# A change to a kernel

A Trainium2 kernel in raw Bass. Each change is traced through the code before it is run; then its result is given, and at the end why.

## The inputs

From the reference program:

~~~python
kernel_name = 'mk_macaron_d1_jaxref_r4_77af8a'
~~~

The reference program's inputs, by name, type and shape:

~~~text
L0_attn_hidden_states: float32 [8, 512, 256]
L0_attn_Wq: float32 [256, 256]
L0_attn_bq: float32 [256]
L0_attn_Wk: float32 [256, 256]
L0_attn_bk: float32 [256]
L0_attn_Wv: float32 [256, 256]
L0_attn_bv: float32 [256]
L0_attn_Wo: float32 [256, 256]
L0_attn_bo: float32 [256]
L0_attn_pos_bias: float32 [16, 128, 128]
L0_ffn_macro_w: float32 [256, 4]
L0_ffn_micro_w: float32 [4, 256, 2]
L0_ffn_gate_w: float32 [8, 256, 512]
L0_ffn_up_w: float32 [8, 256, 512]
L0_ffn_down_w: float32 [8, 512, 256]
~~~

## The kernel

This version passes the check below. Parts that the changes do not touch are left out, as marked.

~~~python
import concourse.bass as bass
from concourse import mybir
from contextlib import ExitStack
F32 = mybir.dt.float32
I32 = mybir.dt.int32
F16 = mybir.dt.float16
ALU = mybir.AluOpType
ACT = mybir.ActivationFunctionType
AX = mybir.AxisListType
P = 128
B, S, D = 8, 512, 256
T = B * S
NT = T // P
TB = S // P
DC = D // P
F = 512
FC = F // P
G, E = 4, 2
NEXP = G * E
NS = NT + G - 1
NR = G + NEXP
C_W, C_MEAN, C_RSTD, C_TOK, RW = D, D + 2, D + 3, D + 4, D + 5
CAP = T + P
SPARE = G * CAP
H, HD = 16, 16
W, STRIDE = 128, 64
NWIN = (S - W) // STRIDE + 1
HQ = 4
NQ = H // HQ
UNITS = NWIN * NQ
HS = 2 * HD
NB = 4
HC = P // HD
# ... lines 34 to 42 left out
H_SCALE = 2.0 ** 15 / (X_SCALE * W_SCALE * (2 * D) ** 2)
WMIN = 1e-12
EXPONENT = 0x7F800000
SCALE_STEPS = 7
LOOK = (3, 4)
SPLIT = (5, 6, 7)
OPEN = 1
NORM_STEPS, ROUTE_STEPS, TABLE_STEPS = 3, 21, 18
# ... lines 51 to 57 stand in the diff
        def sb(name, shape, dt=F32):
            return ctx.enter_context(nc.sbuf_tensor(name, shape, dt))
        def sem(name):
            return ctx.enter_context(nc.semaphore(name))
        sorted_rows = nc.dram_tensor("sorted_rows", [SPARE + P, RW], F32, kind="Internal").ap()
        saved = nc.dram_tensor("saved", [NGU, P, 2 * CH], F16, kind="Internal").ap()
        mid = nc.dram_tensor("mid", [T + (G + 1) * P, D], F32, kind="Internal").ap()
# ... lines 65 to 75 left out
        km = big[:, 0:H * S].rearrange("p (h s) -> p h s", h=H)
# ... lines 77 to 85 left out
        pads = sb("pads", [P, G + 1, RW])
        pads_i = pads[:].bitcast(I32)
        wr = sb("wr", [P, DC, NR])
# ... lines 89 to 95 left out
        xa = sb("xa", [P, TB, D])
        xnt = sb("xnt", [P, DC, S])
        ex = sb("ex", [P, TB, NR])
        sg = sb("sg", [P, TB, NR])
# ... lines 100 to 108 left out
        place = sb("place", [P, TB, G])
# ... lines 110 to 120 left out
        xn = sb("xn", [P, D])
# ... lines 122 to 133 left out
        yt = sb("yt", [P, D])
# ... lines 135 to 147 left out
        nbias = part(H, W)
        wq_s, wk_s, wv_s = part(DC, D), part(DC, D), part(DC, D)
        wo_s = part(DC, D)
        bv_s = part(D)
        bo_s = part(D)
        xb = part(TB, D)
        kt = part(DC, S)
        sbias = part(NB, HQ, W)
        prob = w_all[:, NMAT * CH:(NMAT + AHEAD) * CH].rearrange("p (u h k) -> p u h k", u=NB, h=HQ)
        qt = (part(DC, S), sb("qt1", [P, DC, S])[:])
        va = (part(NWIN, H, HS), sb("va1", [P, NWIN, H, HS])[:])
        pt_s = part(2, HQ * W)
        nmax = part(NB, HQ)
        rsum = part(2, H)
        rinv = part(H)
        rexp = part(H, HD)
        vsum = part(DC * W)
        qkb = part(3, DC)
        inv_count = part(NWIN)
# ... lines 167 to 174 stand in the diff
        wr_loaded, w_loaded, w_reloaded = sem("wr_loaded"), sem("w_loaded"), sem("w_reloaded")
        norm_step, var_ready, rstd_ready = sem("norm_step"), sem("var_ready"), sem("rstd_ready")
        xa_ready, xnt_psum, xnt_ready = sem("xa_ready"), sem("xnt_psum"), sem("xnt_ready")
        logits_done, ex_ready, route_step = sem("logits_done"), sem("ex_ready"), sem("route_step")
        oh_ready, rank_done, pos_ready = sem("oh_ready"), sem("rank_done"), sem("pos_ready")
        scattered = [sem("scattered1"), sem("scattered2")]
        totals_done, table_step, tables_ready, pads_scattered = (sem("totals_done"), sem("table_step"),
                                                                 sem("tables_ready"), sem("pads_scattered"))
# ... lines 183 to 194 left out
        proj_done, k_ready, q_ready, v_ready = sem("proj_done"), sem("k_ready"), sem("q_ready"), sem("v_ready")
        km_loaded = [sem("km_loaded0"), sem("km_loaded1")]
        s_done, sb_ready, p_ready = sem("s_done"), sem("sb_ready"), sem("p_ready")
        pt_psum, pt_ready, pv_done = sem("pt_psum"), sem("pt_ready"), sem("pv_done")
        rinv_ready, rexp_ready, rb_done, vsum_ready, ct_ready = (
            sem("rinv_ready"), sem("rexp_ready"), sem("rb_done"), sem("vsum_ready"), sem("ct_ready"))
        va_shifted, res_biased = sem("va_shifted"), sem("res_biased")
# ... lines 202 to 204 left out
        def prep_use(b):
            return b * 2 + (B - 2) if type(b) is not int or b > 1 else B + b
        def route_use(b):
            return b * 2 + (B + 3) if type(b) is not int or b < B - 2 else 2 * B + b
        def flat(v):
            return v.rearrange("p a d -> p (a d)")
        SIDE = {0: ("stats0",), 1: ("stats1",), 3: ("norm0",), 4: ("norm1",), 5: ("o0",), 6: ("o1", "add0"),
# ... lines 212 to 219 stand in the diff
        def steps(u, first_, last):
            return [s for s in SIDE.get(u, ()) if not (last if s in PREP else first_)]
        def ahead(b, u, last):
            if u + 2 < UNITS:
                return b, u + 2
            return None if last else (b + 1, u + 2 - UNITS)
# ... lines 226 to 240 left out
        def _(sp):
            for s in km_loaded:
                sp.sem_inc(s, OPEN)
            def load_x(r, par):
                sp.dma_start(rows_in(r, tiles)[:, :, 0:D], x_in[bass.ds(r, 1)].rearrange("a (t p) d -> p (a t) d", p=P)
# ... lines 246 to 254 left out
                    sp.wait_ge(x_loaded[par], i * 16)
                    load_x(i * 2 + par, par)
            for e in range(NEXP):
                for k, w, chunks in ((2 * e, gate_w, DC), (2 * e + 1, up_w, DC), (NGU + e, down_w, FC)):
                    sp.dma_start(w32(k).rearrange("p (c n) -> p c n", c=chunks),
# ... lines 260 to 269 stand in the diff
                    at_ = tile_start[0:1, bass.ds(j, 1)] if type(j) is not int else tile_start[0:1, j:j + 1]
                    row = sp.value_load(at_, min_val=0, max_val=SPARE)
                    dst = tiles[:, j, :] if type(j) is int else flat(tiles[:, bass.ds(j, 1), :])
                    sp.dma_start(dst, sorted_rows[bass.ds(row, P), :]).then_inc(xs_loaded, 16)
                def load_after(j):
                    sp.wait_ge(xs_loaded, (j + t0) * 16)
                    load(j)
                load(0)
                if n == 0:
                    sp.wait_ge(w_low, NMAT)
                    with sp.Fori(1, NGU + 1) as j:
                        load_after(j)
                        k = j - 1
                        sp.dma_start(saved[bass.ds(k, 1)].rearrange("a p n -> p (a n)"),
                                     w16[:, bass.ds(k * (2 * CH), 2 * CH)]).then_inc(w_saved, 16)
                with sp.Fori(1 if n else NGU + 1, NS) as j:
                    load_after(j)
            ffn(0)
# ... lines 288 to 298 left out
            def rows_of(b):
                if type(b) is int:
                    return mid[b * S:(b + 1) * S, :].rearrange("(t p) d -> p t d", p=P)
                return mid[bass.ds(b * S, S), :].rearrange("(t p) d -> p t d", p=P)
            def load_batch(b):
# ... lines 304 to 322 stand in the diff
                if not last:
                    sp.wait_ge(k_ready, b * DC + 2 * DC)
# ... lines 325 to 335 stand in the diff
            two_by_two(sp, batch)
            sp.wait_ge(stage_free, B - 1 + OPEN)
            sp.dma_start(stage[:, :, 0:D], rows_of(B - 1)).then_inc(res_loaded, 16)
            sp.wait_ge(res_ready, B * TB + OPEN)
            per = NGU // G
# ... lines 341 to 343 left out
            ffn(1)
            sp.wait_ge(y_scattered, 16 * NS * 2)
        @block.gpsimd
        def _(pool):
            for v, c in ((ident, 0.0), (tri, 1.0), (ones, 1.0), (mhalf, -0.5), (pads, 0.0), (seen, 0.0)):
# ... lines 349 to 362 left out
            pool.iota(pads_i[:, :, C_TOK], pattern=[[P, G + 1]], base=T, channel_multiplier=1).then_inc(const_made, 1)
# ... lines 364 to 366 left out
            def scatter(r, k, rows, place_no, counted):
                pool.wait_ge(rstd_ready, k + 1)
                pool.wait_ge(pos_ready, r + 1)
# ... lines 370 to 373 left out
            def scatter_pads(n):
                pool.wait_ge(tables_ready, n + 1)
                for g in range(G):
                    pool.indirect_dma_start(sorted_rows, bass.IndirectOffsetOnAxis(ap=pad_pos[:, g:g + 1], axis=0),
                                            pads[:, g, :], None).then_inc(pads_scattered, 16)
            def ffn(n, dst):
                def put(j):
                    pool.wait_ge(y_ready, j + (n * NS + 1) + OPEN)
                    pool.sem_inc(scatter_open, 1)
                    pool.indirect_dma_start(dst, bass.IndirectOffsetOnAxis(ap=yidx[:, 0:1], axis=0),
                                            yt[:], None).then_inc(y_scattered, 16)
                    pool.wait_ge(y_scattered, (j + (n * NS + 1)) * 16)
                    pool.sem_inc(y_free, 1)
                with pool.Fori(0, NS) as j:
                    put(j)
            pool.sem_inc(y_free, OPEN)
            pool.sem_inc(stage_free, OPEN)
            power(0, ln_t[:, 5, :], rows_in(0, tiles)[:, :, C_RSTD])
            for r in range(B):
                if r < B - 1:
# ... lines 394 to 399 stand in the diff
                pool.memset(v, 0.0).then_inc(apads_made, 1)
            pool.memset(km[:], 0.0).then_inc(apads_made, 1)
            last_block = S // STRIDE - 1
            over = [(1 if k in (0, last_block) else 2) + (1 if k >= last_block - 1 else 0) for k in range(last_block + 1)]
            for n in range(NWIN):
                for half in range(2):
                    pool.wait_ge(*((icount_made, 2 * n + half) if n or half else (apads_made, 3)))
                    pool.memset(inv_count[half * STRIDE:(half + 1) * STRIDE, n:n + 1],
                                (2.0 if n == NWIN - 1 else 1.0) / over[n + half]).then_inc(icount_made, 1)
            pool.wait_ge(icount_made, 2 * NWIN)
            power(prep_use(0), ln_t[:, 5, :], ln_t[:, 4, :])
            pool.wait_ge(aw_loaded, 16 * ATTN_LOADS)
            def accumulate(b, par, n):
                pool.wait_ge(ct_ready, b * NWIN + (n + 1))
                pool.wait_ge(acc_done if n else ctx_zero, b * NWIN + n if n else b + 1)
                win = ctxt[par][:, :, n * STRIDE:n * STRIDE + W]
                pool.tensor_tensor(win, win, ct[:, (par + n) % 2], ALU.add).then_inc(acc_done, 1)
            def bias_residual(b):
                pool.wait_ge(res_loaded, (b + 1) * 16)
                pool.tensor_tensor(stage[:, :, 0:D], stage[:, :, 0:D],
                                   bo_s.unsqueeze(1).to_broadcast([P, TB, D]), ALU.add).then_inc(res_biased, 1)
            def batch(b, par, first_, last):
                if not last:
                    power(prep_use(b + 1), ln_t[:, 5, :], ln_t[:, 4, :])
                if not first_:
                    pool.wait_ge(o_done, (b - 1) * TB + OPEN)
                    pool.sem_inc(batch_open, 1)
                pool.memset(ctxt[par][:], 0.0).then_inc(ctx_zero, 1)
                if not first_:
                    bias_residual(b - 1)
                    accumulate(b - 1, 1 - par, NWIN - 1)
                for n in range(NWIN - 1):
                    accumulate(b, par, n)
                    if n == 1 and not first_:
                        power(route_use(b - 1), ln_t[:, 5, :], stage[:, :, C_RSTD])
                    if n == 4 and not first_:
                        scatter(b + (B - 1), route_use(b - 1), stage, B, scattered[1])
# ... lines 437 to 440 left out
            accumulate(B - 1, 1, NWIN - 1)
            bias_residual(B - 1)
            power(route_use(B - 1), ln_t[:, 5, :], stage[:, :, C_RSTD])
            scatter(2 * B - 1, route_use(B - 1), stage, B, scattered[1])
            scatter_pads(1)
            ffn(1, out)
        @block.scalar
        def _(act):
# ... lines 449 to 453 left out
            def copy_xnt(k, dst=xnt):
                for c in range(DC):
                    act.wait_ge(xnt_psum, k * DC + (c + 1 + OPEN))
                    nc.scalar.copy(dst[:, c, :], bank[6 + c][:]).then_inc(xnt_ready, 1)
            def exp_logits(r, lg):
                act.wait_ge(logits_done, r + 1)
                nc.scalar.activation(ex[:], lg[:, 0:TB * NR].rearrange("p (t r) -> p t r", r=NR),
                                     ACT.Exp, scale=-1.0).then_inc(ex_ready, 1)
            def ffn(n):
                t0 = n * NS
                def silu(j, e, first_=False):
                    act.wait_ge(gu_done, j * E + (t0 * E + e + 1))
                    if not first_:
                        act.wait_ge(h_ready, j * E + (t0 * E + e - 1))
                    nc.scalar.activation(sl[:, e], bank[2 * e][:], ACT.Silu, scale=back[:, 0:1]).then_inc(silu_done, 1)
                def high_xt(j):
                    act.wait_ge(xt_psum, j + (t0 + 1) + OPEN)
                    nc.scalar.activation(xt[:, 0], bank[7][:, 0:D].rearrange("p (c t) -> p c t", c=DC), ACT.Copy,
                                         scale=X_SCALE).then_inc(xt_high, 1)
                def high_ht(j, e):
                    act.wait_ge(ht_psum, j * E + (t0 * E + e + 1))
                    nc.scalar.copy(ht[:, e, 0], bank[4 + e][:]).then_inc(ht_high, 1)
                nc.scalar.preload_act_table(ACT.Silu)
                high_xt(0)
                silu(0, 0, True)
                high_xt(1)
                silu(0, 1, True)
                high_ht(0, 0)
                with act.Fori(1, NS - 1) as j:
                    silu(j, 0)
                    high_ht(j - 1, 1)
                    high_xt(j + 1)
                    silu(j, 1)
                    high_ht(j, 0)
                j = NS - 1
                silu(j, 0)
                high_ht(j - 1, 1)
                silu(j, 1)
                high_ht(j, 0)
                high_ht(j, 1)
            nc.scalar.preload_act_table(ACT.Exp)
            copy_xnt(0)
            with act.Fori(0, SPLIT[0]) as r:
                exp_logits(r, bank[2])
                copy_xnt(r + 1)
            act.wait_ge(scales_ready, 1)
            for r in SPLIT:
# ... lines 501 to 503 left out
                exp_logits(r, bank[2])
# ... lines 505 to 507 left out
                    high(k)
            ffn(0)
            nc.scalar.preload_act_table(ACT.Exp)
            act.wait_ge(aw_loaded, 16 * ATTN_LOADS)
            nc.scalar.mul(qkb[:, 2, :], qkb[:, 0, :], -1.0 / HD ** 0.5).then_inc(qb_ready, 1)
            act.wait_ge(qb_ready, 1)
# ... lines 514 to 530 stand in the diff
                    act.wait_ge(sb_ready, b * UNITS + (u + 1))
                    if u >= NB or not first_:
                        act.wait_ge(pt_psum, b * UNITS + (u - NB + 1))
                    for h in range(HQ):
                        a = nc.scalar.activation(prob[:, u % NB, h], sbias[:, u % NB, h], ACT.Exp,
# ... lines 536 to 551 stand in the diff
                            copy_k(b + 1, int(s[-1]))
                        if s in ("copy_q0", "copy_q1"):
                            copy_q(b + 1, 1 - par, int(s[-1]))
            copy_xnt(prep_use(0))
            copy_k(0, 0)
            copy_k(0, 1)
# ... lines 558 to 566 stand in the diff
            for s in (xnt_psum, xt_psum, s_done, o_done):
                pe.sem_inc(s, OPEN)
            def transpose(dst, src):
                return nc.tensor.transpose(dst, src, ident[:])
            def turn_batch(k):
                pe.wait_ge(xa_ready, k * TB + TB)
# ... lines 573 to 576 left out
            def logits(r, k, lg, src=xnt):
                pe.wait_ge(xnt_ready, k * DC + DC)
                for t in range(TB):
                    for c in range(DC):
                        mm = nc.tensor.matmul(lg[:, t * NR:(t + 1) * NR], src[:, c, t * P:(t + 1) * P], wr[:, c, :],
                                              start=(c == 0), stop=(c == DC - 1))
                mm.then_inc(logits_done, 1)
            def rank(r, rk):
                pe.wait_ge(oh_ready, r + 1)
                nc.tensor.matmul(rk[:, 0:TB * G], tri[:], oh[:].rearrange("p t g -> p (t g)"), start=True, stop=False)
                nc.tensor.matmul(rk[:, 0:TB * G], ones[:], seen[:, 0:TB].rearrange("p t g -> p (t g)"),
                                 start=False, stop=True).then_inc(rank_done, 1)
            def ffn(n, tot):
# ... lines 590 to 599 left out
                def gate_up(j, g, e, first_=False):
# ... lines 601 to 603 left out
                    for w in range(2):
                        for i, (hx, hw, c) in enumerate(parts(DC)):
                            mm = nc.tensor.matmul(bank[2 * e + w][:], xt[:, hx, c, :],
                                                  flat(gu16[:, bass.ds(g * E + e, 1), w, hw, c, :]),
                                                  start=(i == 0), stop=(i == 3 * DC - 1))
                    mm.then_inc(gu_done, 1)
                def th(j, e):
                    pe.wait_ge(h_ready, j * E + (t0 * E + e + 1))
                    pe.wait_ge(ht_ready, j * E + (t0 * E + e - 1) + OPEN)
# ... lines 613 to 615 left out
                def down(j, g, e):
                    pe.wait_ge(ht_ready, j * E + (t0 * E + e + 1) + OPEN)
                    if e == 0:
                        pe.wait_ge(y_ready, j + t0 + OPEN)
                    for i, (hh, hw, f) in enumerate(parts(FC)):
                        mm = nc.tensor.matmul(bank[6][:, 0:D], ht[:, e, hh, f * P:(f + 1) * P],
                                              flat(d16[:, bass.ds(g * E + e, 1), hw, f, :]),
                                              start=(e == 0 and i == 0), stop=(e == E - 1 and i == 3 * FC - 1))
                    if e == E - 1:
                        mm.then_inc(d_done, 1)
# ... lines 626 to 662 left out
            with pe.Fori(0, SPLIT[0]) as r:
                logits(r, r, bank[2])
                turn_batch(r + 1)
                rank(r, bank[3])
# ... lines 667 to 670 left out
            with pe.Fori(SPLIT[0], B - 1) as r:
                logits(r, r, bank[2])
                turn_batch(r + 1)
                rank(r, bank[3])
            logits(B - 1, B - 1, bank[2])
            rank(B - 1, bank[3])
            ffn(0, bank[2])
            pe.wait_ge(aw_loaded, 16 * ATTN_LOADS)
            pe.wait_ge(apads_made, 3)
            def project(b, m, c, w):
                mm = nc.tensor.matmul(bank[6 + m][:], w[:, c, m * P:(m + 1) * P], xnt[:, c, :],
                                      start=(c == 0), stop=(c == DC - 1))
                if c == DC - 1:
                    mm.then_inc(proj_done, 1)
            def project_v(b, t):
                if t < 2:
                    pe.wait_ge(q_ready, b * DC + (t + 1))
                else:
                    pe.wait_ge(v_ready, b * TB + (t - 1))
                for c in range(DC):
                    mm = nc.tensor.matmul(bank[6 + t % 2][:, 0:D], xnt[:, c, t * P:(t + 1) * P], wv_s[:, c, :],
                                          start=(c == 0), stop=(c == DC - 1))
                mm.then_inc(proj_done, 1)
            def project_out(b, par, t, ready=None):
                if t == 0:
                    pe.wait_ge(acc_done, (b + 1) * NWIN)
                if ready:
                    pe.wait_ge(*ready)
                if t >= 2:
                    pe.wait_ge(res_ready, b * TB + (t - 1) + OPEN)
                for c in range(DC):
                    mm = nc.tensor.matmul(bank[6 + t % 2][:, 0:D], ctxt[par][:, c, t * P:(t + 1) * P], wo_s[:, c, :],
                                          start=(c == 0), stop=(c == DC - 1))
                mm.then_inc(o_done, 1)
# ... lines 705 to 714 stand in the diff
                                 qt[par][:, q * HQ // HC, n * STRIDE:n * STRIDE + W],
                                 km[:, q * HQ:(q + 1) * HQ, n * STRIDE:n * STRIDE + W],
                                 start=True, stop=True).then_inc(s_done, 1)
            def turn(b, u, early):
                pe.wait_ge(p_ready, b * UNITS + (u + 1))
                if not early:
                    pe.wait_ge(pt_ready, b * UNITS + (u - 1))
                for h in range(HQ):
                    tr = transpose(bank[2 + u % 2][:, h * W:(h + 1) * W], prob[:, u % NB, h])
                tr.then_inc(pt_psum, 1)
            def values(b, par, u, first_):
                n, q = divmod(u, NQ)
                if u == 0:
# ... lines 728 to 748 stand in the diff
            def batch(b, par, first_, last):
                for u in range(UNITS):
                    if ahead(b, u, last):
                        b2, u2 = ahead(b, u, last)
                        scores(b2, par if u2 > u else 1 - par, u2, False)
                    turn(b, u, first_ and u < 2)
                    if u:
# ... lines 756 to 766 stand in the diff
                                pe.wait_ge(res_ready, b * TB + OPEN)
                            turn_batch(prep_use(b + 1))
                        if s[0] == "k":
                            m, c = int(s[1]), int(s[2])
                            if m == 0 and c == 0:
                                pe.wait_ge(xnt_ready, prep_use(b + 1) * DC + DC)
                            project(b + 1, m, c, wk_s)
                        if s[0] == "q":
# ... lines 775 to 784 stand in the diff
                            project_out(b - 1, 1 - par, t, (v_ready, b * TB + (TB - 1 + t)) if t < 2 else None)
                        if s == "turn_route":
                            pe.wait_ge(res_ready, b * TB + OPEN)
                            if not last:
# ... lines 789 to 797 stand in the diff
                for c in range(DC):
                    project(0, m, c, wk_s)
            for m in range(DC):
                pe.wait_ge(k_ready, m + 1)
                for c in range(DC):
                    project(0, m, c, wq_s)
            for t in range(TB):
                project_v(0, t)
            pe.wait_ge(v_ready, TB)
            scores(0, 0, 0, True)
# ... lines 808 to 820 stand in the diff
            for s in (ht_ready, y_ready, res_ready):
                dve.sem_inc(s, OPEN)
            class Chain:
                def __init__(self, name, start):
                    self.name, self.start, self.n = name, start, 0
                def __call__(self, ins):
                    self.n += 1
# ... lines 828 to 836 left out
            def norm_stats(k, src, mean):
                step = Chain(norm_step, k * NORM_STEPS)
                for t in range(TB):
                    if t == TB // 2:
                        yield
                    i = nc.vector.bn_stats(stats[:, t, :], src[:, t, 0:D])
# ... lines 843 to 849 left out
                step(nc.vector.tensor_scalar(v, v, 1.0 / D, LN_EPS, ALU.mult, ALU.add))
                assert step.n == NORM_STEPS
                nc.vector.tensor_tensor(var, v, dd, ALU.add).then_inc(var_ready, 1)
            def normalise(k, src, mean, rstd, half=None):
                dve.wait_ge(rstd_ready, k + 1)
                dve.wait_ge(xnt_psum, k * DC + OPEN)
                for t in range(TB) if half is None else range(half * TB // 2, (half + 1) * TB // 2):
                    nc.vector.tensor_scalar(xa[:, t, :], src[:, t, 0:D], mean[:, t:t + 1], rstd[:, t:t + 1],
                                            ALU.subtract, ALU.mult).then_inc(xa_ready, 1)
# ... lines 859 to 862 left out
            def norm_route(k, st, half=None):
                normalise(k, st, st[:, :, C_MEAN], st[:, :, C_RSTD], half)
            def choose(r, rows):
                step = Chain(route_step, r * ROUTE_STEPS)
                dve.wait_ge(ex_ready, r + 1)
# ... lines 868 to 894 left out
            def find_place(r, place_no, rk, step):
                dve.wait_ge(rank_done, r + 1)
                step(nc.vector.tensor_tensor(place[:], rk[:, 0:TB * G].rearrange("p (t g) -> p t g", g=G),
                                             bc(gcap[:], 1, [P, TB, G]), ALU.add))
                step(nc.vector.tensor_tensor(place[:], place[:], oh[:], ALU.mult))
                step(nc.vector.tensor_reduce(posf[:], place[:], AX.X, ALU.add))
                assert step.n == ROUTE_STEPS - 1, step.n
                dst = pos[:, place_no] if type(place_no) is int else flat(pos[:, bass.ds(place_no, 1)])
                step(nc.vector.tensor_copy(dst, posf[:]))
                dve.sem_inc(pos_ready, 1)
            def tables(n, tot):
                step = Chain(table_step, n * TABLE_STEPS)
                dve.wait_ge(totals_done, n + 1)
                step(nc.vector.tensor_scalar(tot_i[:, 0], tot[:, 0:G], float(P - 1), None, ALU.add))
                step(nc.vector.tensor_single_scalar(tot_i[:, 1], tot_i[:, 0], 7, ALU.arith_shift_right))
                nc.vector.memset(base[:, 0:1], 0.0)
                nc.vector.scalar_tensor_tensor(out=padf[:], in0=tot[:, 0:G], scalar=part_no[:], in1=gcap[:],
                                               op0=ALU.add, op1=ALU.add)
                step(nc.vector.tensor_copy(need[:], tot_i[:, 1]))
                nc.vector.tensor_copy(pad_pos[:], padf[:])
                nc.vector.tensor_scalar(jump[:], need[:], -float(P), float(CAP), ALU.mult, ALU.add)
                for g in range(G):
                    step(nc.vector.tensor_tensor(base[:, g + 1:g + 2], base[:, g:g + 1], need[:, g:g + 1], ALU.add))
                grp, row, a, c = (tt[:, i, :] for i in range(4))
                nc.vector.tensor_scalar(grp, tile_no[:], base[:, 1:2], None, ALU.is_ge)
                step(nc.vector.tensor_scalar(row, tile_no[:], float(P), None, ALU.mult))
                for g in range(1, G):
                    if g > 1:
                        nc.vector.tensor_scalar(a, tile_no[:], base[:, g:g + 1], None, ALU.is_ge)
                    step(nc.vector.tensor_scalar(c, tile_no[:], base[:, g:g + 1], jump[:, g - 1:g], ALU.is_ge, ALU.mult))
                    if g > 1:
                        nc.vector.tensor_tensor(grp, grp, a, ALU.add)
                    step(nc.vector.tensor_tensor(row, row, c, ALU.add))
                nc.vector.tensor_scalar(a, tile_no[:], base[:, G:G + 1], None, ALU.is_ge)
                step(nc.vector.tensor_scalar(c, row, -1.0, float(SPARE), ALU.mult, ALU.add))
                step(nc.vector.tensor_tensor(c, c, a, ALU.mult))
                step(nc.vector.tensor_tensor(row, row, c, ALU.add))
                nc.vector.tensor_copy(tile_group[:], grp)
                nc.vector.memset(seen[:, TB], 0.0)
                step(nc.vector.tensor_copy(tile_start[:], row))
                assert step.n == TABLE_STEPS, step.n
                dve.sem_inc(tables_ready, 1)
            def ffn(n):
# ... lines 938 to 942 left out
                def norm_tile(j):
                    dve.wait_ge(xs_loaded, (j + (t0 + 1)) * 16)
                    dve.wait_ge(xt_psum, j + t0 + OPEN)
                    nc.vector.tensor_scalar(xn[:], of_tile(tiles, j, 0, D), of_tile(tiles, j, C_MEAN, C_MEAN + 1),
# ... lines 947 to 960 left out
                def low_xt(j):
                    dve.wait_ge(xt_high, j + (t0 + 1))
                    nc.vector.scalar_tensor_tensor(out=xt[:, 1], in0=bank[7][:, 0:D].rearrange("p (c t) -> p c t", c=DC),
# ... lines 964 to 968 left out
                def finish(j):
                    dve.wait_ge(d_done, j + (t0 + 1))
                    dve.wait_ge(y_free, j + t0 + OPEN)
                    nc.vector.tensor_copy(yidx[:], of_tile(tiles_i, j, C_TOK, C_TOK + 1))
                    nc.vector.scalar_tensor_tensor(out=yt[:], in0=bank[6][:, 0:D], scalar=back[:, 2:3], in1=of_tile(tiles, j, 0, D),
# ... lines 974 to 1030 left out
            def route(r, x_count, between=None):
# ... lines 1032 to 1042 left out
                find_place(r, r, bank[3], step)
# ... lines 1044 to 1053 left out
            tables(0, bank[2])
            ffn(0)
            dve.wait_ge(xb_loaded, 16)
            whole(norm_stats(prep_use(0), xb, mean_b[:]))
            normalise(prep_use(0), xb, mean_b[:], ln_t[:, 4, :])
# ... lines 1059 to 1061 left out
            dve.wait_ge(icount_made, 2 * NWIN)
            def copy_v(b, par, t):
                def pairs(v):
                    return v.rearrange("p (a e i) -> p a e i", e=2, i=HD)
                dve.wait_ge(proj_done, b * NPROJ + (2 * DC + t + 1))
                dst = va[par][:, 2 * t].rearrange("p (a b) (f i) -> p a (b f) i", b=2, i=HD)[:, :, 0:4:3, :]
                nc.vector.tensor_tensor(dst, pairs(bank[6 + t % 2][:, 0:D]), pairs(bv_s), ALU.add).then_inc(v_ready, 1)
            def biased(b, u, early=False):
                dve.wait_ge(s_done, b * UNITS + (u + 1) + OPEN)
# ... lines 1071 to 1073 left out
                for h in range(HQ):
                    i = nc.vector.tensor_tensor_reduce(out=sbias[:, u % NB, h], in0=bank[u % 2][:, h * W:(h + 1) * W],
                                                       in1=nbias[:, (u % NQ) * HQ + h], scale=1.0, scalar=BIG,
# ... lines 1077 to 1083 left out
            def inverse(b, par, n, early=False):
                dve.wait_ge(p_ready, b * UNITS + (n + 1) * NQ)
                nc.vector.reciprocal(rinv, rsum[:, (par + n) % 2]).then_inc(rinv_ready, 1)
                dve.wait_ge(rinv_ready, b * NWIN + (n + 1))
                if not early:
                    dve.wait_ge(rb_done, b * NWIN + n)
                nc.vector.tensor_scalar(rexp[:], bc(rinv, 2, [P, H, HD]), inv_count[:, n:n + 1], None,
                                        ALU.mult).then_inc(rexp_ready, 1)
            def weigh(b, par, n, early=False):
                dve.wait_ge(rb_done, b * NWIN + (n + 1))
# ... lines 1094 to 1100 stand in the diff
                dve.wait_ge(o_done, b * TB + (t + 1) + OPEN)
                nc.vector.tensor_tensor(stage[:, t, 0:D], bank[6 + t % 2][:, 0:D], stage[:, t, 0:D],
                                        ALU.add).then_inc(res_ready, 1)
            def batch(b, par, first_, last):
                step = None
                for u in range(UNITS):
                    if ahead(b, u, last):
                        b2, u2 = ahead(b, u, last)
                        biased(b2, u2, first_ and 2 <= u2 < NB)
                    copy_pt(b, u, first_ and u < 2)
                    n = u // NQ - 1
                    if u % NQ == 0:
                        if n >= 0:
# ... lines 1114 to 1120 stand in the diff
                            weigh(b - 1, 1 - par, NWIN - 1)
                    for s in steps(u, first_, last):
                        if s == "stats0":
                            dve.wait_ge(xb_loaded, (b + 2) * 16)
                            norm = norm_stats(prep_use(b + 1), xb, mean_b[:])
                            next(norm)
                        if s == "r_stats0":
                            dve.wait_ge(res_ready, b * TB + OPEN)
                            r_norm = stats_route(route_use(b - 1), stage, stage_i, (b - 1) * TB)
# ... lines 1130 to 1134 left out
                        if s in ("norm0", "norm1"):
                            normalise(prep_use(b + 1), xb, mean_b[:], ln_t[:, 4, :], int(s[-1]))
                        if s in ("r_norm0", "r_norm1"):
                            norm_route(route_use(b - 1), stage, int(s[-1]))
                        if s in ("copy_v0", "copy_v1", "copy_v2", "copy_v3"):
                            copy_v(b + 1, 1 - par, int(s[-1]))
                        if s in ("add0", "add1", "add2", "add3"):
                            add_residual(b - 1, int(s[-1]))
                        if s == "choose0":
                            parts = choose(b + (B - 1), stage)
# ... lines 1145 to 1151 stand in the diff
            biased(0, 1, True)
            two_by_two(dve, batch)
            inverse(B - 1, 1, NWIN - 1)
            weigh(B - 1, 1, NWIN - 1)
            for t in range(TB):
                add_residual(B - 1, t)
            dve.wait_ge(res_ready, B * TB + OPEN)
# ... lines 1159 to 1165 stand in the diff
        'L0_attn_Wo', 'L0_attn_bo', 'L0_attn_pos_bias', 'L0_ffn_macro_w', 'L0_ffn_micro_w', 'L0_ffn_gate_w',
        'L0_ffn_up_w', 'L0_ffn_down_w']
def kernel(**inputs):
    import numpy as _np
    import concourse.bacc as _bacc
    from concourse import mybir as _mybir
    from concourse.bass_utils import run_bass_kernel_spmd as _run
# ... lines 1173 to 1178 left out
    args.append(nc.dram_tensor("out_0", (T + (G + 1) * P, D), F32, kind="ExternalOutput").ap())
    macaron_kernel(nc, *args)
    r = _run(nc, [arrays], core_ids=[0])
    return r.results[0]["out_0"][:T].reshape(B, S, D)
~~~

## The check

Each version is built for the chip and then run in the instruction-level simulator with its race detector on. The run must end, and the outputs must be finite and agree with the reference within bounds. A version can fail by a data race, a semaphore race, a deadlock, NaN or inf, wrong values, a read of memory that it has not written, or a refusal by the build. The simulator fills memory that was never written with NaN and refuses most reads of bytes that still belong to an earlier tile.

## Change 1, to the kernel above

~~~diff
--- before.py
+++ after.py
@@ -51,7 +51,7 @@
 CONSTS = 6 + 2 * G + 3 + 3
 NPROJ = 2 * DC + TB
 ATTN_LOADS = 9
-SHIFTS = NWIN - 1
+SHIFTS = 2
 def macaron_kernel(nc, x_in, Wq, bq, Wk, bk, Wv, bv, Wo, bo, pos_bias, macro_w, micro_w, gate_w, up_w, down_w, out):
     ctx = ExitStack()
     with ctx:
@@ -167,8 +167,6 @@
         ct = sb("ct", [P, 2, DC, W])
         ctxt = (sb("ctxt0", [P, DC, S]), sb("ctxt1", [P, DC, S]))
         bank = [ctx.enter_context(nc.psum_tensor(f"bank{i}", [P, 512], F32)) for i in range(8)]
-        lg2 = bank[5][:, DC * W:DC * W + TB * NR]
-        rk2 = bank[5][:, DC * W + TB * NR:DC * W + TB * (NR + G)]
         xnt_r = sl
         const_made, spare_written = sem("const_made"), sem("spare_written")
         x_loaded = [sem("x_loaded0"), sem("x_loaded1")]
@@ -212,8 +210,8 @@
                 7: ("o2", "add1"), 8: ("o3", "add2"), 9: ("turn_prep", "add3"), 10: ("copy_prep", "r_stats0"),
                 11: ("k00", "r_stats1"), 12: ("k01", "copy_k0"), 13: ("k10", "r_norm0"), 14: ("k11", "copy_k1", "r_norm1"),
                 15: ("turn_route",), 16: ("copy_route",), 17: ("logits", "q00"), 18: ("q01", "copy_q0", "choose0"),
-                19: ("q10", "choose1"), 20: ("q11", "copy_q1", "choose2", "rank"), 21: ("v0", "choose3"),
-                22: ("v1", "copy_v0"), 23: ("v2", "copy_v1", "place"), 24: ("v3", "copy_v2"), 25: ("copy_v3",)}
+                19: ("q10", "choose1"), 20: ("q11", "copy_q1", "rank", "choose2"), 21: ("choose3", "place"),
+                22: ("v0",), 23: ("v1", "copy_v0"), 24: ("v2", "copy_v1"), 25: ("v3", "copy_v2"), 26: ("copy_v3",)}
         PREP = ("stats0", "stats1", "norm0", "norm1", "turn_prep", "copy_prep", "k00", "k01", "k10", "k11", "copy_k0",
                 "copy_k1", "q00", "q01", "q10", "q11", "copy_q0", "copy_q1", "v0", "v1", "v2", "v3",
                 "copy_v0", "copy_v1", "copy_v2", "copy_v3")
@@ -260,10 +258,11 @@
                                   w[e].rearrange("(c p) n -> p c n", p=P)).then_inc(w_loaded, 16)
             sp.wait_ge(const_made, CONSTS)
             sp.dma_start(sorted_rows[SPARE:SPARE + P, :], pads[:, G, :]).then_inc(spare_written, 16)
+            sp.dma_start(mid[T:T + (G + 1) * P, :].rearrange("(g p) d -> p g d", p=P), pads[:, :, 0:D]).then_inc(spare_written, 16)
             def ffn(n):
                 t0 = n * NS
                 sp.wait_ge(tables_ready, n + 1)
-                sp.wait_ge(spare_written, 16)
+                sp.wait_ge(spare_written, 32)
                 sp.wait_ge(scattered[n], 16 * TB * B)
                 sp.wait_ge(pads_scattered, 16 * G * (n + 1))
                 def load(j):
@@ -304,19 +303,16 @@
                 sp.dma_start(xb, rows_of(b)).then_inc(xb_loaded, 16)
             def mask_keys(b, half):
                 cols = slice(half * S // 2, (half + 1) * S // 2)
-                for h in range(H):
-                    r = HD * (h % HC)
-                    sp.dma_start(km[r:r + HD, h, cols], kt[r:r + HD, h // HC, cols]).then_inc(km_loaded[half], 16)
+                km2 = km.rearrange("p (c h) s -> p c h s", c=DC)
+                for h in range(HC):
+                    r = HD * h
+                    sp.dma_start(km2[r:r + HD, :, h, cols], kt[r:r + HD, :, cols]).then_inc(km_loaded[half], 16)
             def shift_values(b, par):
                 sp.wait_ge(v_ready, b * TB + TB)
                 v = va[par]
-                for n in range(1, NWIN, 2):
-                    sp.dma_start(v[0:STRIDE, n], v[STRIDE:W, n - 1]).then_inc(va_shifted, 16)
-                    sp.dma_start(v[STRIDE:W, n], v[0:STRIDE, n + 1]).then_inc(va_shifted, 16)
+                sp.dma_start(v[0:STRIDE, 1:NWIN:2], v[STRIDE:W, 0:NWIN - 1:2]).then_inc(va_shifted, 16)
+                sp.dma_start(v[STRIDE:W, 1:NWIN:2], v[0:STRIDE, 2:NWIN:2]).then_inc(va_shifted, 16)
             def batch(b, par, first_, last):
-                if not last:
-                    sp.wait_ge(xa_ready, (prep_use(b) + 1) * TB)
-                    load_batch(b + 1)
                 if not first_:
                     sp.wait_ge(stage_free, b - 1 + OPEN)
                     sp.dma_start(stage[:, :, 0:D], rows_of(b - 1)).then_inc(res_loaded, 16)
@@ -325,11 +321,14 @@
                     sp.wait_ge(s_done, b * UNITS + 4 * NQ + OPEN)
                     mask_keys(b + 1, 0)
                     shift_values(b + 1, 1 - par)
+                    sp.wait_ge(xa_ready, (prep_use(b + 1) + 1) * TB)
+                    load_batch(b + 2)
                     sp.wait_ge(s_done, b * UNITS + UNITS + OPEN)
                     mask_keys(b + 1, 1)
             sp.wait_ge(y_scattered, 16 * NS)
             load_batch(0)
             sp.wait_ge(k_ready, DC)
+            load_batch(1)
             mask_keys(0, 0)
             mask_keys(0, 1)
             shift_values(0, 0)
@@ -394,6 +393,7 @@
                     power(r + 1, ln_t[:, 5, :], rows_in(r + 1, tiles)[:, :, C_RSTD])
                 scatter(r, r, rows_in(r, tiles), r, scattered[0])
             scatter_pads(0)
+            pool.wait_ge(spare_written, 32)
             ffn(0, mid)
             pool.wait_ge(w_saved, 16 * NGU)
             for v in va:
@@ -514,17 +514,17 @@
             def copy_k(b, m):
                 act.wait_ge(proj_done, b * NPROJ + (m + 1))
                 if m == 0:
-                    act.wait_ge(km_loaded[1], b * (16 * H) + OPEN)
+                    act.wait_ge(km_loaded[1], b * (16 * HC) + OPEN)
                 nc.scalar.activation(kt[:, m, :], bank[6 + m][:], ACT.Identity, bias=qkb[:, 1, m:m + 1]).then_inc(k_ready, 1)
             def copy_q(b, par, m):
                 act.wait_ge(proj_done, b * NPROJ + (DC + m + 1))
                 nc.scalar.activation(qt[par][:, m, :], bank[6 + m][:], ACT.Identity, bias=qkb[:, 2, m:m + 1],
                                      scale=-1.0 / HD ** 0.5).then_inc(q_ready, 1)
-            def copy_values(b, n):
+            def copy_values(b, par, n):
                 act.wait_ge(pv_done, b * UNITS + (n + 1) * NQ)
                 if n or type(b) is not int or b:
                     act.wait_ge(ct_ready, b * NWIN + n)
-                nc.scalar.copy(vsum, bank[4][:, 0:DC * W]).then_inc(vsum_ready, 1)
+                nc.scalar.copy(vsum, bank[4 + (par + n) % 2][:, 0:DC * W]).then_inc(vsum_ready, 1)
             def batch(b, par, first_, last):
                 for u in range(UNITS):
                     n, q = divmod(u, NQ)
@@ -536,16 +536,16 @@
                                                  bias=nmax[:, u % NB, h:h + 1], scale=-1.0,
                                                  accum_out=rsum[:, (par + n) % 2, q * HQ + h:q * HQ + h + 1])
                     a.then_inc(p_ready, 1)
-                    if q == 1:
+                    if q == 3:
                         if n:
-                            copy_values(b, n - 1)
+                            copy_values(b, par, n - 1)
                         elif not first_:
-                            copy_values(b - 1, NWIN - 1)
-                    for s in steps(u, first_, last):
+                            copy_values(b - 1, 1 - par, NWIN - 1)
+                    for s in steps(u - 2, first_, last):
                         if s == "copy_route":
                             copy_xnt(route_use(b - 1), xnt_r)
                         if s == "logits":
-                            exp_logits(b + (B - 1), lg2)
+                            exp_logits(b + (B - 1), bank[7])
                         if s == "copy_prep":
                             copy_xnt(prep_use(b + 1))
                         if s in ("copy_k0", "copy_k1"):
@@ -558,9 +558,9 @@
             copy_q(0, 0, 0)
             copy_q(0, 0, 1)
             two_by_two(act, batch)
-            copy_values(B - 1, NWIN - 1)
+            copy_values(B - 1, 1, NWIN - 1)
             copy_xnt(route_use(B - 1), xnt_r)
-            exp_logits(2 * B - 1, lg2)
+            exp_logits(2 * B - 1, bank[7])
             ffn(1)
         @block.tensor
         def _(pe):
@@ -705,10 +705,10 @@
             def scores(b, par, u, early):
                 n, q = divmod(u, NQ)
                 if u == 0:
-                    pe.wait_ge(km_loaded[0], (b + 1) * (16 * H) + OPEN)
+                    pe.wait_ge(km_loaded[0], (b + 1) * (16 * HC) + OPEN)
                     pe.wait_ge(q_ready, (b + 1) * DC)
                 if u == 3 * NQ:
-                    pe.wait_ge(km_loaded[1], (b + 1) * (16 * H) + OPEN)
+                    pe.wait_ge(km_loaded[1], (b + 1) * (16 * HC) + OPEN)
                 if not early:
                     pe.wait_ge(sb_ready, b * UNITS + (u - 1))
                 nc.tensor.matmul(bank[u % 2][:].rearrange("p (h k) -> p h k", h=HQ),
@@ -728,21 +728,20 @@
                     pe.wait_ge(v_ready, (b + 1) * TB)
                 if u == NQ:
                     pe.wait_ge(va_shifted, (b + 1) * (16 * SHIFTS))
-                if q == 0 and (n or not first_):
-                    pe.wait_ge(vsum_ready, b * NWIN + n)
+                if q == 0 and (n >= 2 or not first_):
+                    pe.wait_ge(ct_ready, b * NWIN + (n - 1))
                 pe.wait_ge(pt_ready, b * UNITS + (u + 1))
                 for h in range(HQ):
                     m, pair = divmod((q * HQ + h) // 2, HC // 2)
-                    mm = nc.tensor.matmul(bank[4][HS * pair:HS * (pair + 1), m * W:(m + 1) * W],
+                    mm = nc.tensor.matmul(bank[4 + (par + n) % 2][HS * pair:HS * (pair + 1), m * W:(m + 1) * W],
                                           va[par][:, n, q * HQ + h, :], pt_s[:, u % 2, h * W:(h + 1) * W],
                                           start=(h % 2 == 0), stop=(h % 2 == 1))
                 mm.then_inc(pv_done, 1)
-            def factors(b, n, first_=False):
+            def factors(b, par, n):
                 pe.wait_ge(rexp_ready, b * NWIN + (n + 1))
-                if n or not first_:
-                    pe.wait_ge(ct_ready, b * NWIN + n)
+                pe.wait_ge(vsum_ready, b * NWIN + (n + 1))
                 for m in range(DC):
-                    mm = nc.tensor.matmul(bank[5][:, m * W:(m + 1) * W],
+                    mm = nc.tensor.matmul(bank[4 + (par + n) % 2][:, (DC + m) * W:(DC + m + 1) * W],
                                           rexp[:, m * HC:(m + 1) * HC, :].rearrange("p h i -> p (h i)"), ident[:],
                                           start=True, stop=True)
                 mm.then_inc(rb_done, 1)
@@ -756,11 +755,11 @@
                         values(b, par, u - 1, first_)
                     elif not first_:
                         values(b - 1, 1 - par, UNITS - 1, False)
-                    if u % NQ == 1:
+                    if u % NQ == 2:
                         if u > NQ:
-                            factors(b, u // NQ - 1, first_)
+                            factors(b, par, u // NQ - 1)
                         elif not first_:
-                            factors(b - 1, NWIN - 1)
+                            factors(b - 1, 1 - par, NWIN - 1)
                     for s in steps(u, first_, last):
                         if s == "turn_prep":
                             if not first_:
@@ -775,10 +774,15 @@
                             m, c = int(s[1]), int(s[2])
                             if c == 0:
                                 pe.wait_ge(k_ready, b * DC + (DC + m + 1))
-                                if m == 0 and not first_:
-                                    pe.wait_ge(xnt_ready, route_use(b - 1) * DC + DC)
+                                if not first_:
+                                    if m == 0:
+                                        pe.wait_ge(xnt_ready, route_use(b - 1) * DC + DC)
+                                    else:
+                                        pe.wait_ge(ex_ready, b + B)
                             project(b + 1, m, c, wq_s)
                         if s in ("v0", "v1", "v2", "v3"):
+                            if s == "v0" and not first_:
+                                pe.wait_ge(pos_ready, b + B)
                             project_v(b + 1, int(s[1]))
                         if s in ("o0", "o1", "o2", "o3"):
                             t = int(s[1])
@@ -789,9 +793,11 @@
                                 pe.wait_ge(k_ready, b * DC + 2 * DC)
                             turn_batch(route_use(b - 1))
                         if s == "logits":
-                            logits(b + (B - 1), route_use(b - 1), lg2, xnt_r)
+                            logits(b + (B - 1), route_use(b - 1), bank[7], xnt_r)
                         if s == "rank":
-                            rank(b + (B - 1), rk2)
+                            if not last:
+                                pe.wait_ge(q_ready, b * DC + (DC + 1))
+                            rank(b + (B - 1), bank[6])
             turn_batch(prep_use(0))
             pe.wait_ge(xnt_ready, prep_use(0) * DC + DC)
             for m in range(DC):
@@ -808,13 +814,13 @@
             scores(0, 0, 1, True)
             two_by_two(pe, batch)
             values(B - 1, 1, UNITS - 1, False)
-            factors(B - 1, NWIN - 1)
+            factors(B - 1, 1, NWIN - 1)
             for t in range(TB):
                 project_out(B - 1, 1, t, (xnt_ready, route_use(B - 2) * DC + DC) if t < 2 else None)
             pe.wait_ge(res_ready, B * TB + OPEN)
             turn_batch(route_use(B - 1))
-            logits(2 * B - 1, route_use(B - 1), lg2, xnt_r)
-            rank(2 * B - 1, rk2)
+            logits(2 * B - 1, route_use(B - 1), bank[7], xnt_r)
+            rank(2 * B - 1, bank[6])
             ffn(1, bank[6])
         @block.vector
         def _(dve):
@@ -1094,7 +1100,7 @@
                 dve.wait_ge(vsum_ready, b * NWIN + (n + 1))
                 if not early:
                     dve.wait_ge(acc_done, b * NWIN + (n - 1))
-                nc.vector.tensor_tensor(ct[:, (par + n) % 2], bank[5][:, 0:DC * W].rearrange("p (c k) -> p c k", c=DC),
+                nc.vector.tensor_tensor(ct[:, (par + n) % 2], bank[4 + (par + n) % 2][:, DC * W:2 * DC * W].rearrange("p (c k) -> p c k", c=DC),
                                         vsum.rearrange("p (c k) -> p c k", c=DC), ALU.mult).then_inc(ct_ready, 1)
             def add_residual(b, t):
                 dve.wait_ge(res_biased, b + 1)
@@ -1114,7 +1120,7 @@
                             inverse(b, par, n, first_ and n == 0)
                         elif not first_:
                             inverse(b - 1, 1 - par, NWIN - 1)
-                    if u % NQ == 2:
+                    if u % NQ == 3:
                         if n >= 0:
                             weigh(b, par, n, first_ and n < 2)
                         elif not first_:
@@ -1145,7 +1151,7 @@
                         if s in ("choose0", "choose1", "choose2", "choose3"):
                             step = next(parts)
                         if s == "place":
-                            find_place(b + (B - 1), B, rk2, step)
+                            find_place(b + (B - 1), B, bank[6], step)
             for t in range(TB):
                 copy_v(0, 0, t)
             biased(0, 0, True)
@@ -1159,7 +1165,7 @@
             whole(stats_route(route_use(B - 1), stage, stage_i, (B - 1) * TB))
             norm_route(route_use(B - 1), stage)
             step = whole(choose(2 * B - 1, stage))
-            find_place(2 * B - 1, B, rk2, step)
+            find_place(2 * B - 1, B, bank[6], step)
             tables(1, bank[6])
             ffn(1)
 _INS = ['L0_attn_hidden_states', 'L0_attn_Wq', 'L0_attn_bq', 'L0_attn_Wk', 'L0_attn_bk', 'L0_attn_Wv', 'L0_attn_bv',
~~~

### Trace

1. Hunks in order.
- `SHIFTS` 6 to 2.
- `lg2`/`rk2` in bank 5 removed.
- `SIDE`: place moves to 21, v0..v3 to 22..25, copy_v3 to 26.
- SP: a second `spare_written` DMA zeroes `mid[T:]`; waits become 32.
- `mask_keys`: 8 DMAs per half. `shift_values`: 2 DMAs.
- `load_batch` runs two batches ahead, after `shift_values`.
- Pool: waits `spare_written` before `ffn(0, mid)`.
- ACT: `copy_values` at q==3 from bank 4/5; side steps at `u - 2`; logits in bank 7.
- PE: `values` and `factors` share bank `4 + (par + n) % 2`; logits bank 7, rank bank 6, new waits.
- DVE: `weigh` at u%4==3 from the upper half; `find_place` from bank 6.

2. Do the merged DMAs move the same bytes? HC = 8, DC = 2, so `km2[:, c, h]` is head 8c+h, and r = 16h matches. Eight DMAs of 16 give 128 = `16 * HC`, the number used by `copy_k` and `scores`. For shifts, NWIN = 7: destinations 1,3,5 take 0,2,4 and then 2,4,6. Two DMAs give 32 = `16 * SHIFTS`. The counts agree.

3. Bank 4/5 ping-pong. Window n uses columns 0:256 for `values`, 256:512 for `factors`. `values` window n waits `ct_ready, b*7 + (n-1)`, which is weigh n-2, the last user of that bank. For n=0 of a later batch that is b*7-1, window 5 of b-1, parity (1-par+5)%2 = par: the right bank. `factors` waits `vsum_ready ... n+1`, so ACT has left the bank, and `weigh` waits `rb_done`. The two matmul pairs of each unit finish before another `start` clears bits, so no partial sum is lost. Closed by those waits.

4. Can `factors` deadlock, as PE at u=10 waits for a copy that ACT makes at u=11? ACT u=11 needs `sb_ready` of unit 11, from DVE iteration 9 and `scores` issued at PE u=9; `pv_done` of unit 7 comes at PE u=8; weigh 0 is at DVE u=7. All lie behind PE u=10. At u=2 of a later batch, ACT u=3 needs unit 3, scored at PE u=1. It moves.

5. Side steps on ACT two units late. PE k00 at u=11 needs copy_prep at ACT u=12: unit 12 is scored at PE u=10. turn_route at 15 needs copy_k1 at ACT 16: scored at 14. logits at 17 needs ACT 18: scored at 16. rank at 20 needs `q_ready` from ACT 20. q10 at 19 needs exp at ACT 19. No cycle in these. Whether `oh_ready` comes by choose2 is in left-out lines, but rank stays at 20 and choose2 stays at 20.

6. Banks 6 and 7 in the loop. Logits in bank 7 wait `xnt_ready`; q10 waits `ex_ready, b + B`, and exp for r=b+7 makes r+1 = b+8. Rank in bank 6 waits copy_q0 by `q_ready, b*DC + DC + 1`. v0 waits `pos_ready, b + B`, made by `find_place`. The loop is covered.

7. The tail: `rank(2 * B - 1, bank[6])` is followed on PE by `ffn(1, bank[6])`, whose totals go to `tot` = bank 6, while DVE reads `rk` in `find_place`. Before, rank was in bank 5. Is there a wait for `pos_ready`? The lines 590 to 599 are left out, so this stays an open possible bank conflict.

8. `load_batch(b + 2)`. It stands under `if not last`, so batch b=6 issues `load_batch(8)`. Rows 8*512..4607 of `mid`, which has 4096+640 = 4736 rows: within bounds. The new zero DMA writes those spare rows; `pool.wait_ge(spare_written, 32)` orders it before the scatters. So the read is of written memory.

9. Who waits for that load? Loads 0..8 make `xb_loaded` 9*16 = 144. DVE waits `xb_loaded, (b + 2) * 16` in stats0, a PREP step, skipped when `last`. The greatest wait is b=6: 128, which is load 7. Earlier loads are safe: load 2, for instance, is issued in batch 0 after `xa_ready` of prep 1 and awaited at b=1. Load 8 has no printed waiter; the former code issued at most load 7, which stats0 awaited.

10. Does anything touch `xb` after it? `xb = part(TB, D)` comes from the same `part` pool as `va[0]`, which Pool may clear only after `pool.wait_ge(w_saved, 16 * NGU)`: the parts lie over the saved gate/up weights. After `two_by_two`, SP waits `stage_free`, loads `stage`, waits `res_ready, B * TB + OPEN`, then sets `per = NGU // G` for the reload of the weights (`w_reloaded`; its lines 341 to 343 are left out). None of the printed waits is on load 8's own count: `stage_free` and `res_ready` come from Pool and DVE, which do not wait for `xb_loaded` 144.

11. Could SP's queue order close that? The Trainium skill's DMA page says two DMAs through the same engine or queue are not ordered, and that the completion semaphore is the ordering the author has. So, if only its own count proves load 8 complete, load 8's write to `xb` and the reload's write of the same bytes are unordered writes. In time, load 8 would normally land a batch earlier, so values may still come out right, but a race detector needs the edge.

12. Other movement: the first `load_batch(1)` follows `k_ready, DC`, which implies normalisation of batch 0, so `xb` is free there. `copy_values` on `vsum` waits `ct_ready`.

13. Weighing: counts, the bank 4/5 scheme and the step order hold up. The strongest fault is the surplus load of batch 8 into `xb`, likely with no ordering before the weight reload overwrites that storage; bank 6 shared by the last rank and the totals is a second, possible one. Both would be reported as unordered accesses. The exact reload lines are unseen, which leaves some chance of a pass. The forecast is a data race.

Verdict before the run: it fails with a data race (chance of passing: 24 in 100).

### Result

The version failed with a data race.

~~~text
PsumBankConflict: PSUM bank conflict (core 0): DVE READ(bank6) and the earlier PE WRITE(bank6) both use PSUM bank 6, partitions 0-31, and nothing orders them: the earlier instruction is PE instruction #4706 and engine DVE is only synchronized with PE instructions through #4705.
Prior Instruction I-5509 :  PE Matmult out=[dt.float32@bank6_set:[[512, 128], [1, 4]]] in=[dt.float32@seen_set+16:[[20, 128], [1, 4]], dt.float32@ones_set:[[128, 128], [1, 128]]] start_tensor_calc=True stop_tensor_calc=True tile_size=(128, 128) tile_position=(0, 0)  update:S[totals_done]++1
Current Instruction I-9494 : DVE TensorTensor wait:S[rank_done]>=16 out=[dt.float32@place_set:[[16, 128], [1, 16]]] in=[dt.float32@bank6_set:[[512, 128], [1, 16]], dt.float32@gcap_set:[[4, 128], [0, 4], [1, 4]]] op=AluOpType.add  update:S[route_step]++1
~~~

## Trying a fix

Step 7 found it: #4706, I-5509 (`totals_done`), writes `bank6` unordered with DVE's I-9494 (`rank_done` >= 16), the last `find_place` read. PE must wait for `pos_ready` 2 * B = 16. Steps 9 to 11's load 8 is given its wait too: `xb_loaded` 9 * 16 = 144.

~~~diff
--- before.py
+++ after.py
@@ -337,4 +337,5 @@
             sp.dma_start(stage[:, :, 0:D], rows_of(B - 1)).then_inc(res_loaded, 16)
             sp.wait_ge(res_ready, B * TB + OPEN)
+            sp.wait_ge(xb_loaded, (B + 1) * 16)
             per = NGU // G
             for g in range(G):
@@ -822,4 +823,5 @@
             logits(2 * B - 1, route_use(B - 1), bank[7], xnt_r)
             rank(2 * B - 1, bank[6])
+            pe.wait_ge(pos_ready, 2 * B)
             ffn(1, bank[6])
         @block.vector
~~~

The last `find_place` depends only on `rank_done` and earlier work, so PE's wait cannot close a cycle, and it orders the bank 6 read before the totals. Loads 0 and 1 plus seven from batches 0 to 6 make `xb_loaded` 144, so SP's wait is reachable. It orders load 8 before the weight reload. The remaining risk is a fault past the first stop, likely in the tail or in lines left out. Chance of passing: 85 in 100.

The patched version passed the check.

The run confirms the `pos_ready` wait: PE's totals now follow the last bank 6 read. It was not run on a chip. The `xb_loaded` hunk guesses at left-out lines 341 to 343. The hunk only adds order: SP's wait on `res_ready` before the reload already follows `res_loaded` of later loads on the same queue. Giving the totals a bank other than 6, in `ffn` and `tables`, is another place to mend.

## Why change 1 failed

The message reports that nothing orders the two accesses to bank 6. The Trainium skill's PSUM page gives the rule: a TensorE write and a VectorE read of one bank and quadrant at the same time raise `PSUM_COLLISION`, and the read mostly gets wrong data. Before the change, `rk2` in bank 5 and the totals in bank 6 were separate. On a chip the read would mostly come back wrong when they overlap; the totals can also overwrite rank columns 0 to 3. Not run on one.

The trace in hindsight. The forecast was right, but its main cause is one that no run showed: it ranked the load of batch 8 first and the real pair second.

Step 7 decided it, naming the bank 6 pair and leaving it open on left-out lines; the message closes that doubt.

Step 11's "are unordered writes" overlooks that SP's wait on `res_ready` follows `res_loaded` of later loads on the same queue. No run reported such a pair, and the patched version adds a wait there, so its pass does not decide the point.

Step 13 is wrong: "The strongest fault is the surplus load". The fault shown is the totals write in bank 6. Its "Both would be reported as unordered accesses" is unsupported: the run reported the bank 6 pair alone.

Recounted sound: 128, 32, 144, rows to 4607, and the unit orders of steps 3 to 6.

To carry over. When a change moves a PSUM result to a bank that the next stage also uses, follow PE past the last call in the tail and look for a wait on the reader of the first result; the producer's own completion semaphore does not hold back a later write.
